# A change to a kernel

A Trainium2 kernel in Tile. Each change is traced through the code before it is run; then its result is given, and at the end why.

## The inputs

From the reference program:

~~~python
kernel_name = 'mk_decoder_preln_d4_seqx_r8_5da453'
~~~

The reference program's inputs, by name, type and shape:

~~~text
x: float32 [32, 128, 128]
ctx_1024: float32 [32, 128, 128]
mask_BxS2_ik0: int32 [32, 128]
mask_BxSxS2_fk0: float32 [32, 128, 128]
L0_attn_in_proj_w: float32 [800, 128]
L0_attn_conv_w: float32 [512, 4]
L0_attn_conv_b: float32 [512]
L0_attn_dt_bias: float32 [32]
L0_attn_A_log: float32 [32]
L0_attn_D_skip: float32 [32]
L0_attn_norm_w: float32 [256]
L0_attn_out_proj_w: float32 [128, 256]
L0_attn_ln_w: float32 [128]
L0_attn_ln_b: float32 [128]
L0_xattn_Wq1: float32 [128, 512]
L0_xattn_Wk1: float32 [128, 512]
L0_xattn_Wv1: float32 [128, 512]
L0_xattn_Wk2: float32 [128, 512]
L0_xattn_Wv2: float32 [128, 512]
L0_xattn_Wo: float32 [512, 128]
L0_xattn_bo: float32 [128]
L0_ffn_gate_w: float32 [16, 128]
L0_ffn_gate_bias: float32 [16]
L0_ffn_Wg: float32 [16, 64, 128]
L0_ffn_Wu: float32 [16, 64, 128]
L0_ffn_Wd: float32 [16, 128, 64]
L0_ffn_Ws_g: float32 [128, 128]
L0_ffn_Ws_u: float32 [128, 128]
L0_ffn_Ws_d: float32 [128, 128]
L1_attn_Wc_down: float32 [128, 64]
L1_attn_Wq_up: float32 [64, 128]
L1_attn_Wkv_up: float32 [64, 16]
L1_attn_Wc_proj: float32 [128, 128]
L1_xattn_Wq: float32 [128, 128]
L1_xattn_bq: float32 [128]
L1_xattn_Wk: float32 [128, 128]
L1_xattn_bk: float32 [128]
L1_xattn_Wv: float32 [128, 128]
L1_xattn_bv: float32 [128]
L1_xattn_Wo: float32 [128, 128]
L1_xattn_bo: float32 [128]
L1_ffn_rw1: float32 [128, 128]
L1_ffn_rb1: float32 [128]
L1_ffn_rw2: float32 [128, 8]
L1_ffn_rb2: float32 [8]
L1_ffn_ew1: float32 [8, 128, 256]
L1_ffn_eb1: float32 [8, 256]
L1_ffn_ew2: float32 [8, 256, 128]
L1_ffn_eb2: float32 [8, 128]
L2_attn_wq: float32 [128, 128]
L2_attn_bq: float32 [128]
L2_attn_wk: float32 [128, 128]
L2_attn_bk: float32 [128]
L2_attn_wv: float32 [128, 128]
L2_attn_bv: float32 [128]
L2_xattn_wq: float32 [128, 128]
L2_xattn_wk: float32 [128, 128]
L2_xattn_wv: float32 [128, 128]
L2_xattn_fc_w: float32 [128, 128]
L2_xattn_fc_b: float32 [128]
L2_xattn_rel_table: float32 [511, 16]
L2_ffn_Wr: float32 [128, 8]
L2_ffn_Wu: float32 [7, 128, 512]
L2_ffn_Wg: float32 [7, 128, 512]
L2_ffn_Wd: float32 [7, 512, 128]
L2_ffn_Wu_s: float32 [128, 512]
L2_ffn_Wg_s: float32 [128, 512]
L2_ffn_Wd_s: float32 [512, 128]
L3_attn_key_param: float32 [1, 32, 128]
L3_attn_Wq: float32 [128, 128]
L3_attn_bq: float32 [128]
L3_attn_Wk: float32 [128, 128]
L3_attn_bk: float32 [128]
L3_attn_Wv: float32 [128, 128]
L3_attn_bv: float32 [128]
L3_attn_Wo: float32 [128, 128]
L3_attn_bo: float32 [128]
L3_xattn_Wout: float32 [128, 128]
L3_xattn_bout: float32 [128]
L3_ffn_weight_q: int8 [128, 128]
L3_ffn_weight_scale: float32 [128]
L3_ffn_bias: float32 [128]
~~~

## The kernel

This version passes the check below. Parts that the changes do not touch are left out, as marked.

~~~python
from contextlib import ExitStack
import numpy as np
import concourse.bacc as bacc
import concourse.bass as bass
import concourse.tile as tile
from concourse import mybir
from concourse.bass_utils import run_bass_kernel_spmd
F32 = mybir.dt.float32
BF16 = mybir.dt.bfloat16
I32 = mybir.dt.int32
I8 = mybir.dt.int8
AF = mybir.ActivationFunctionType
ALU = mybir.AluOpType
AX = mybir.AxisListType
PSUM = bass.MemoryType.PSUM
B, S, D = 32, 128, 128
VALS = 6
CBLS = 4
HALF = B * S // 2
G = 8
J = 4
UNIT = 1536
EPS = 1e-5
NEG = -(2.0**99)
class Columns:
    def __init__(self):
        self.at, self.parts, self.n = {}, [], 0
    def add(self, name, a):
        a = np.asarray(a)
        assert a.ndim == 2 and a.shape[0] <= 128, (name, a.shape)
        self.at[name] = (a.shape[0], self.n, a.shape[1])
        self.parts.append(a)
        self.n += a.shape[1]
    def array(self, rows=128):
        out = np.zeros((rows, self.n), np.float32)
# ... lines 36 to 38 left out
    def view(self, t, name, rows=None):
        r, c, n = self.at[name]
        return t[0 : rows or r, c : c + n]
def constants():
    p = np.arange(128)
    c = Columns()
    c.add("ident", np.eye(128))
    c.add("upper", (p[:, None] <= p[None, :]) * 1.0)
    c.add("ones4", np.broadcast_to(np.repeat(np.eye(4), 8, 1).reshape(1, -1), (128, 128)))
    head = p // 32 * 8 + p % 8
    c.add("spread", (head[:, None] == np.arange(256)[None, :] // 8) * (p[:, None] % 32 // 8 == 1) * 1.0)
    c.add("count", np.broadcast_to(np.arange(40), (128, 40)))
    c.add("row", p[:, None] * 1.0)
    c.add("hm16", (p[:, None] // 8 == np.arange(16)[None, :]) * 1.0)
    c.add("n4", (p[:, None] % 32 // 8 == np.arange(4)[None, :]) * 1.0)
    c.add("m4", (p[:, None] // 32 == np.arange(4)[None, :]) * 1.0)
    k = p % 32
    c.add("means", (p[:, None] // 32 == p[None, :] // 32) * (k[:, None] <= k[None, :]) / (k[None, :] + 1.0))
    c.add("minus", -1.0 * (k[:, None] == 0))
    for e in (4, 8, 16):
# ... lines 59 to 65 stand in the diff
    c.add("causalT", np.where(p[None, :] < p[:, None], NEG, 0.0))
    return c
def split(w):
    n = w.shape[0] // 128
    return w.reshape(n, 128, -1).transpose(1, 0, 2).reshape(128, -1)
def by_slot(w):
    o = np.zeros((w.shape[0], 4, 4, 4, 8), np.float32)
    for n in range(4):
        o[:, n, :, n] = w.reshape(-1, 4, 4, 8)[:, :, n]
    return o.reshape(-1, 512)
def layout(i):
# ... lines 77 to 83 stand in the diff
    first.add("norm_w", split(i["L0_attn_norm_w"][:, None]))
    first.add("D", split(np.repeat(i["L0_attn_D_skip"], 8)[:, None]))
    first.add("flip", np.eye(128)[::-1])
    p, q = np.arange(128), np.arange(64)
    first.add("hm24", (p[:, None] % 8 == np.arange(8)[None, :]) * (p[:, None] % 32 < 24) * 1.0)
# ... lines 89 to 97 stand in the diff
    wide.add("x0_bo", i["L0_xattn_bo"][None])
    rows.add("L3_attn_bv", i["L3_attn_bv"][None])
    for name in ("L2_attn_bv", "L1_ffn_rb2", "L1_xattn_bv", "L1_xattn_bo", "L2_xattn_fc_b", "L3_attn_bo", "L3_xattn_bout"):
        wide.add(name, i[name][None])
    small.add("a1_down", i["L1_attn_Wc_down"])
    small.add("a1_q", i["L1_attn_Wq_up"])
    small.add("a1_k", np.tile(i["L1_attn_Wkv_up"][:, :8], (1, 16)))
# ... lines 105 to 118 left out
    for name in ("L1_xattn_bq", "L2_attn_bq", "L2_attn_bk", "L3_attn_bq", "L3_attn_bk", "L1_ffn_rb1"):
        small.add(name, i[name][:, None])
    small.add("x1_bk", i["L1_xattn_bk"][:, None])
    small.add("f1_eb1", split(i["L1_ffn_eb1"].reshape(-1)[:, None]))
    small.add("f1_eb2", np.tile(i["L1_ffn_eb2"], (3, 1)))
# ... lines 124 to 129 left out
    units = []
    def unit(*parts):
        n = sum(a.shape[1] for a in parts)
        units.append(np.concatenate([*parts, np.zeros((128, UNIT - n), np.float32)], 1))
    unit(i["L0_xattn_Wq1"], i["L0_xattn_Wk1"], i["L0_xattn_Wk2"])
    unit(i["L0_xattn_Wv1"], i["L0_xattn_Wv2"], split(i["L0_xattn_Wo"]))
    unit(i["L0_ffn_Wg"].transpose(2, 0, 1).reshape(128, 1024))
    unit(i["L0_ffn_Wu"].transpose(2, 0, 1).reshape(128, 1024))
    unit(split(i["L0_ffn_Wd"].transpose(0, 2, 1).reshape(1024, 128)))
    up = i["L1_ffn_ew1"].transpose(1, 0, 2).reshape(128, 2048)
    down = split(i["L1_ffn_ew2"].reshape(2048, 128))
    unit(up[:, :1024])
    unit(up[:, 1024:], down[:, :512])
    unit(down[:, 512:])
    shared = (i["L2_ffn_Wu_s"], i["L2_ffn_Wg_s"], split(i["L2_ffn_Wd_s"]))
    unit(*shared)
    experts = [(i["L2_ffn_Wu"][e], i["L2_ffn_Wg"][e], split(i["L2_ffn_Wd"][e])) for e in range(7)] + [shared]
    experts = np.concatenate([np.concatenate(parts, 1) for parts in experts], 0)
    return first, small, wide, rows, np.concatenate(units, 1), experts
class Ordered:
    def __init__(self, tc, engine):
        self.tc, self.engine, self.kept, self.last, self.made = tc, engine, False, None, None
    def keep(self, kept):
        self.kept, self.last = kept, None
    def __getattr__(self, name):
        f = getattr(self.engine, name)
        def call(*args, **kwargs):
            d = self.made = f(*args, **kwargs)
            if self.kept:
                if self.last is not None:
                    info = mybir.DependencyInfo(mybir.DependencyClass.NoSync, mybir.DependencyReason.DATA)
                    self.tc.add_manual_dep(d.ins, self.last.name, info, reason="the order of the program")
                if "dma" not in name:
                    self.last = d.ins
            return d
        return call
def program(ctx, tc, cols, x, ctxt, mask, drop, dfirst, dsmall, dwide, drows, dunits, dexperts, dconst, drel, dwq, out):
    nc = tc.nc
    V, A, T = (Ordered(tc, engine) for engine in (nc.vector, nc.scalar, nc.tensor))
    P, SY = Ordered(tc, nc.gpsimd), nc.sync
    cfirst, csmall, cwide, crows, cconst = cols
    const = ctx.enter_context(tc.tile_pool(name="const", bufs=1))
    units = ctx.enter_context(tc.tile_pool(name="units", bufs=4))
    big = ctx.enter_context(tc.tile_pool(name="big", bufs=1))
    mid = ctx.enter_context(tc.tile_pool(name="mid", bufs=1))
    sm = ctx.enter_context(tc.tile_pool(name="sm", bufs=4))
    dram = ctx.enter_context(tc.tile_pool(name="dram", bufs=1, space=bass.MemoryType.DRAM))
    pp = ctx.enter_context(tc.tile_pool(name="pp", bufs=2, space=PSUM))
    def ps(shape=(128, 512), dtype=F32):
        return pp.tile(list(shape), dtype, tag="ps", name="ps", bufs=2)
# ... lines 180 to 187 left out
    def gmid(shape=(128, 512), dtype=F32):
        return mid.tile(list(shape), dtype, tag="gmid", name="gmid", bufs=10)
    def bmid(shape=(128, 512)):
        return mid.tile(list(shape), F32, tag="bmid", name="bmid", bufs=5)
    def small(*shape):
        n = int(np.prod(shape))
        return sm.tile([128, *shape], F32, tag=f"s{n}", name="s", bufs=4 if n < 128 else 2)
    def follow(*engines):
        for e in (V, A, T, P):
            e.keep(e in engines)
    def mm(o, lhsT, rhs, start=True, stop=True):
        T.matmul(o, lhsT=lhsT, rhs=rhs, start=start, stop=stop)
    def turn_over(o, t):
        T.transpose(o, t, ident)
    def flat(t):
        return t.rearrange("p a b -> p (a b)")
    def bc(ap, axis, n):
        ap = ap.unsqueeze(axis)
        shape = list(ap.shape)
        shape[axis] = n
        return ap.to_broadcast(shape)
    turn = [0]
    def evac(o, p):
        turn[0] ^= 1
        if turn[0]:
            A.copy(o, p)
        else:
            V.tensor_copy(o, p)
# ... lines 216 to 236 stand in the diff
    W = {n: csmall.view(ws, n) for n in csmall.at}
    U = {}
    def load_units(*which):
        for u in which:
            t = units.tile([128, UNIT], F32, tag="unit", name=f"u{u}")
            SY.dma_start(out=t, in_=dunits[:, u * UNIT : (u + 1) * UNIT])
            U[u] = t
    ones1 = K["ones"][0:1, :]
    ones4 = K["ones4"]
    onesb = const.tile([128, 128], BF16, name="onesb")
    V.memset(onesb, 1.0)
    identb = const.tile([128, 128], BF16, name="identb")
# ... lines 249 to 256 stand in the diff
    wq8 = const.tile([128, 32], I32, name="wq8")
    wq = const.tile([128, 128], BF16, name="wq")
    def load_ctx(i):
        t = gmid((128, J, D))
        SY.dma_start(out=t, in_=ctxt[i * J : i * J + J].rearrange("b s d -> s b d"))
        return t
# ... lines 263 to 268 left out
    def norm(src, o, by=None, by2=None):
# ... lines 270 to 279 left out
        P.tensor_tensor(rs, rs, K["nhalf"], ALU.pow)
# ... lines 281 to 284 left out
    def norm_act(src, o):
# ... lines 286 to 291 left out
        P.tensor_tensor(rs, rs, K["nhalf"], ALU.pow)
        yield
        V.scalar_tensor_tensor(sh, mv[:, :, 0], -1.0, rs, ALU.mult, ALU.mult)
        for j in range(J):
            A.activation(o[:, j, :], src[:, j, :], AF.Identity, bias=sh[:, j : j + 1], scale=rs[:, j : j + 1])
        yield
    def layernorm_act(i):
        xn = mid.tile([128, J, D], F32, tag="xn", name="xn", bufs=2)
        steps = norm_act(xg[i], xn)
        next(steps)
        yield
        next(steps)
        xnT = mid.tile([128, 512], F32, tag="xnT", name="xnT", bufs=2)
        transposed(xn, xnT, A.copy)
        yield xnT
    def layernorm(i, xn=None, xnT=None):
        if xn is None:
            xn = mid.tile([128, J, D], F32, tag="xn", name="xn", bufs=2)
            xnT = mid.tile([128, 512], F32, tag="xnT", name="xnT", bufs=2)
        norm(xg[i], xn)
        transposed(xn, xnT, A.copy)
        return xn, xnT
    def normed(i):
        xn = mid.tile([128, J, D], F32, tag="xn", name="xn", bufs=2)
# ... lines 316 to 321 left out
        P.tensor_tensor(rs, rs, K["nhalf"], ALU.pow)
# ... lines 323 to 337 left out
    def first_k_steps(v, e, k, sel, n):
        tile_of = bmid if n * e * e <= 512 else bbig
# ... lines 340 to 365 left out
        tiles = [sm.tile([128, J, 128], BF16, tag="cbl", name="wparts", bufs=CBLS) for _ in range(2)]
# ... lines 367 to 384 left out
    def expand_keys(w, src, bias=None):
# ... lines 386 to 404 left out
        held, probs, turned, outs, ahead = {}, {}, {}, {}, {}
# ... lines 406 to 511 left out
    def attention16_turned(*layers):
        held, shifts, turned, sums, outs, ahead = {}, {}, {}, {}, {}, {}
        groups = len(layers) * G
        last = groups * J
# ... lines 516 to 539 left out
        def probabilities(n):
            g, j = n // J, n % J
            _, scale, _, _, _, extra, bias = layers[g // G]
# ... lines 543 to 614 left out
        def go_round(n, others, then):
            g, j = n // J, n % J
            if n + 2 < last:
# ... lines 618 to 625 left out
            if n >= last - 6:
                next(then, None)
            if n < last:
                weighted(n, 0)
            if n + 1 < last:
                probabilities(n + 1)
            if n < last:
                weighted(n, 1)
            if n + 2 < last:
# ... lines 635 to 638 left out
            next(others, None)
# ... lines 640 to 647 left out
    def linearT(w, src, bias=None, scale=1.0):
        p = ps()
        mm(p, w, src)
        o = gmid()
        if bias is not None:
            A.activation(o, p, AF.Identity, bias=bias, scale=scale)
        else:
            A.mul(o, p, scale)
        return o
    def head_values(src, w, bv):
        p, f = ps((128, J, 128)), bmid((128, J, 128))
        for j in range(J):
            mm(p[:, j], src[:, j * 128 : (j + 1) * 128], w)
        A.copy(f, p)
        tiles = []
        for j in range(J):
            v, fj = values_tile(), f[:, j].rearrange("p (r n e) -> p r n e", r=4, n=4)
            if bv is None:
                P.tensor_copy(diagonal(v), fj)
            else:
                P.tensor_tensor(diagonal(v), fj, bv.rearrange("p (r n e) -> p r n e", r=4, n=4), ALU.add)
            tiles.append(v)
# ... lines 670 to 716 stand in the diff
            p, z, t = ps((128, J, 128)), mid.tile([128, J, 128], F32, tag="val", name="z", bufs=VALS), bmid((128, J, 128))
            mm(flat(p), W0["zd"][:, b * 128 : b * 128 + 128], norms[g])
            A.copy(z, p)
            A.activation(t, z, AF.Tanh, scale=0.5)
            yield
            V.scalar_tensor_tensor(z, t, 1.0, z, ALU.add, ALU.mult)
            zs[g, b] = z
            yield
        def normalize(src, o):
            st, mv, kinds = small(J, 6), small(J, 2), small(4, J)
            rs, sh, more = (kinds[:, k] for k in range(3))
# ... lines 728 to 732 left out
            P.tensor_tensor(rs, rs, K["nhalf"], ALU.pow)
            yield
            V.scalar_tensor_tensor(sh, mv[:, :, 0], -1.0, rs, ALU.mult, ALU.mult)
            V.tensor_scalar(more, rs, 1.0, None, ALU.add)
            yield
            for j in range(J):
                A.activation(o[:, j, :], src[:, j, :], AF.Identity, bias=sh[:, j : j + 1], scale=rs[:, j : j + 1])
            yield
            for j in range(J):
                A.activation(src[:, j, :], src[:, j, :], AF.Identity, bias=sh[:, j : j + 1], scale=more[:, j : j + 1])
        def entry(g):
            xn = mid.tile([128, J, D], F32, tag="xn", name="xn", bufs=2)
            steps = normalize(xg[g], xn)
            for _ in range(3):
                next(steps)
                yield
            norms[g] = transposed(xn, mid.tile([128, 512], F32, tag="xnT", name="xnT", bufs=2), A.copy)
            yield
            next(steps, None)
            P.tensor_tensor(xg[g], xg[g], bc(WW["m_ln_b"], 1, J), ALU.add)
            yield
        def decays(g):
            xnT, side = norms[g], sides[g % 2]
# ... lines 756 to 758 left out
            for j in range(J):
                mm(p[:, j], xnT[:, j * 128 : (j + 1) * 128], W0["zd"][:, 256:288])
            V.tensor_tensor(dt, p, bc(WW["m_dt_bias"], 1, J), ALU.add)
            yield
            A.activation(dt, dt, AF.Tanh, scale=0.5)
            yield
            V.tensor_scalar(dt, dt, 0.0495, 0.0505, ALU.mult, ALU.add)
            V.tensor_tensor(dA, dt, bc(na, 1, J), ALU.mult)
            V.tensor_scalar(dt, dt, 1.0 / 16, None, ALU.mult)
            dA4 = dA.rearrange("p j (r n) -> p j r n", r=4)
            V.tensor_scalar(side[:, :, 0, :, 16:24], dA4, -1.0, None, ALU.mult)
            V.tensor_copy(side[0:64, :, 1, :, 0:8], dA4[0:64])
            V.tensor_copy(side[64:128, :, 1, :, 8:16], dA4[64:128])
            yield
            p = ps((64, J, 32))
            mm(p.rearrange("p j h -> p (j h)"), W0["past64"], dA[0:64].rearrange("p j h -> p (j h)"))
            A.activation(dte[0:64], p, AF.Exp)
# ... lines 776 to 779 left out
        def first(n):
            i, j = n // J, n % J
            side, B, C = sides[i % 2], convs[i, 2], convs[i, 3]
            dt, dte = dts[i]
            xt, xd, xe, right = xts[n % 2], xds[n % 3], xes[n % 3], rights[n % 2]
            p = ps((128, 320))
            left, edge = (side[:, j, k].rearrange("p r c -> p (r c)") for k in range(2))
            mm(p[:, 256:320], edge, W0["fold64"])
            mm(p[:, 128:256], left, W0["upper64"])
# ... lines 789 to 792 left out
            cbl = sm.tile([128, 384], F32, tag="cbl", name="cbl", bufs=CBLS)
            A.copy(cbl[:, 0:320], p)
            A.activation(cbl[:, 320:384], p[:, 256:320], AF.Exp)
            P.tensor_tensor(right, bc(cbl[:, 256:320], 1, 8), bc(W0["hm24"], 2, 64), ALU.mult)
            p = ps((128, 256))
            for c in range(2):
                turn_over(p[:, c * 128 : (c + 1) * 128], convs[i, c][:, j, :])
            A.copy(xt, p)
            P.tensor_tensor(diagonal(xd), xt.rearrange("p (a n e) -> p a n e", a=8, n=4),
# ... lines 802 to 816 stand in the diff
            for h in range(2):
# ... lines 818 to 824 stand in the diff
            if j == 0:
                sums[i] = [acc((128, 2, J, 64)) for _ in range(2)]
                offs[i] = gmid((128, 2, J, 64))
            for b in range(2):
                for k in range(4):
                    for r in range(4):
                        for ch in range(2):
                            rows = slice(64 * ch, 64 * ch + 64)
                            mm(sums[i][ch][32 * r : 32 * r + 32, b, j], flat(xd[rows, 4 * b + r, k]), m[rows, 16 * b + 4 * r + k],
                               k == 0, k == 3)
            p = ps((128, 2, 2, 64))
            for b in range(2):
                mm(p[:, 0, b], xe[:, 128 * b : 128 * b + 128], cbl[0:64, 64:128])
            for b in range(2):
                mm(p[:, 1, b], K["spread"][:, 128 * b : 128 * b + 128], cbl[:, 320:384])
            A.copy(cbl[:, 128:384], p.rearrange("p s b q -> p (s b q)"))
# ... lines 841 to 848 stand in the diff
                    at = slice(64 * ch, 64 * ch + 64)
                    V.scalar_tensor_tensor(y[:, :, at], convs[g, b][:, :, at], W0["D"][:, b : b + 1], sums[g][ch][:, b], ALU.mult, ALU.add)
# ... lines 851 to 871 stand in the diff
                mm(msp[:, j : j + 1], sq[0][:, j], K["ones"][:, 0:1])
            st, mv, rs = small(J, 6), small(J, 2), small(J)
            V.tensor_scalar(rs, msp, EPS / 256, EPS * 1e-5, ALU.mult, ALU.add)
            for j in range(J):
                V.bn_stats(st[:, j, :], ln[:, j, :])
            for j in range(J):
                V.bn_aggr(mv[:, j, :], st[:, j, :])
            V.tensor_tensor(rs, mv[:, :, 1], rs, ALU.add)
            P.tensor_tensor(rs, rs, K["nhalf"], ALU.pow)
            yield
            for j in range(J):
                V.scalar_tensor_tensor(ln[:, j, :], ln[:, j, :], rs[:, j : j + 1], WW["m_ln_w"], ALU.mult, ALU.mult)
            V.tensor_tensor(xg[g], xg[g], ln, ALU.add)
            yield
        def go(what, g, *more):
            if 0 <= g < G:
                key = what, g, *more
                if key not in late:
# ... lines 890 to 943 stand in the diff
            elif j == 2:
# ... lines 945 to 959 stand in the diff
            if 0 <= n + 1 < G * J:
                weighted(n + 1, 0)
            if 0 <= n < G * J:
                third(n)
# ... lines 964 to 985 stand in the diff
        next(lead)
        go(joined, G - 1)
        next(lead)
        go(joined, G - 1)
        follow()
        return late[joined, G - 1]
    def layer1():
        ua, ub = U[0], U[1]
        ctxs, normal, sources, keys, queries, values, probs, outs, heads = ({} for _ in range(9))
        def prepare(i, step):
# ... lines 996 to 998 left out
            else:
                transposed(ctxs.pop(i), ctxT[i], A.copy)
                sources[i] = turned_over(normal.pop(i))
                P.tensor_tensor(xg[i], xg[i], bc(WW["x0_bo"], 1, J), ALU.add)
        def project_in(n):
# ... lines 1004 to 1007 left out
            q, k = gmid((128, 4, 128)), keys[n // 2][:, n % 2]
            for w, src, o, copy in ((0, sources[i], q, A.copy), (1, sources[i], k[:, :, 0:128], V.tensor_copy),
                                    (2, ctxT[i], k[:, :, 128:256], A.copy)):
# ... lines 1011 to 1013 left out
                copy(o, p)
# ... lines 1015 to 1022 left out
        def scores(n, c2):
# ... lines 1024 to 1033 left out
            V.tensor_reduce(m, s.rearrange("p h c k -> p (h c) k"), AX.X, ALU.max)
            V.tensor_scalar(m, m, -0.125, None, ALU.mult)
            def exponentials():
                for half in range(2):
                    for k in range(2):
                        h = 4 * c2 + 2 * k + half
                        A.activation(pr[:, h, :], s[:, half, k, :], AF.Exp, bias=m[:, 2 * half + k : 2 * half + k + 1], scale=0.125,
# ... lines 1041 to 1077 left out
        last = G * J
# ... lines 1079 to 1138 left out
    def layer2():
# ... lines 1140 to 1187 left out
        def group(i, cwT, pick, then):
            xnT = heads.pop(i)[0]
            oT = acc()
            def up(c):
                block = slice(c * 128, (c + 1) * 128)
# ... lines 1193 to 1205 left out
            for c in range(9):
                block = slice(c * 128, (c + 1) * 128)
# ... lines 1208 to 1213 left out
                if c > 1 and i + 1 == G:
                    next(then, None)
# ... lines 1216 to 1220 left out
    def layer3():
        pasts = []
        for name in ("causal", "causalT"):
            rows, past = gmid((128, 4, 128)), sm.tile([128, 4, 128], BF16, tag="cbl", name="past", bufs=CBLS)
            _, at, n = cconst.at[name]
            for r in range(4):
                SY.dma_start(out=rows[32 * r : 32 * r + 32], in_=dconst[:, at : at + n].rearrange("(a p) k -> p a k", p=32))
            V.tensor_copy(past, rows)
            pasts.append(past)
        def corners(past, r):
            at = slice(32 * r, 32 * r + 32)
            return [(slice(32 * a, 32 * a + 32), identb[at, at], bc(past[at, a], 1, 4)) for a in range(4)]
        def before(i, h):
# ... lines 1234 to 1238 left out
            mm(p[0:64, :], W["a1_down"], xnT)
            lat = gmid((64, 512))
            A.copy(lat, p[0:64, :])
            def late():
                h["kT"] = linearT(W["a1_k"], lat)
                h["q"] = linearT(W["a1_q"], lat)
                h["k"], h["qx"] = gbig((128, 4, 512)), bbig((128, 4, 512))
                for n in range(4):
                    P.tensor_scalar(h["k"][:, n, :], h["kT"], K["n4"][:, n : n + 1], None, ALU.mult)
# ... lines 1248 to 1252 left out
            for n in range(4):
                V.tensor_scalar(h["qx"][:, n, :], h["q"], K["n4"][:, n : n + 1], None, ALU.mult)
# ... lines 1255 to 1257 left out
            for j in range(J):
                mm(pv[:, j, :], lat[:, j * 128 : (j + 1) * 128], W["a1_v"])
            A.copy(f, pv)
            P.tensor_copy(diagonal(v)[:, 0:J], bc(f, 2, 4))
            h["v"] = lambda j, r, n: flat(v[:, j, n])
        return before, 8**-0.5, lambda i, j, r: corners(pasts[0], r), W["a1_o"], None, lambda r: corners(pasts[1], r), None
    def layer4():
        masks = {}
        mi32, mb32 = small(128).bitcast(I32)[0:B], small(64).bitcast(BF16)[0:B]
        SY.dma_start(out=mi32, in_=mask)
        V.tensor_scalar(mb32, mi32, 0.0, -1e20, ALU.is_equal, ALU.mult)
# ... lines 1269 to 1276 stand in the diff
            yield
            mb = masks[i] = gmid((128, J * S), BF16)
            V.tensor_scalar(mb, mi, 0.0, -1e20, ALU.is_equal, ALU.mult)
            xnT = turned_over(xn)
            yield
            h["k"] = expand_keys(W["x1_Wk"], ctxT[i], W["x1_bk"])
            yield
            h["q"] = linearT(W["x1_Wq"], xnT, W["L1_xattn_bq"], 8**-0.5)
            yield
            h["v"] = head_values(ctxT[i], W["x1_Wv"], WW["L1_xattn_bv"])
# ... lines 1287 to 1289 left out
        return before, 1.0, extra, W["x1_Wo"], WW["L1_xattn_bo"], None, lambda i, j: hidden[:, i * J + j : i * J + j + 1]
    def layer5():
        heads = {}
        def front(i):
# ... lines 1294 to 1296 left out
            else:
                xn = mid.tile([128, J, D], F32, tag="xn", name="xn", bufs=2)
# ... lines 1299 to 1304 left out
            mm(p, W["f1_rw1"], xnT)
            hT = gmid()
            if i == 0:
                t = bmid()
                A.activation(hT, p, AF.Identity, bias=W["L1_ffn_rb1"])
                A.activation(t, hT, AF.Tanh, scale=0.5)
                yield
                V.scalar_tensor_tensor(hT, t, 1.0, hT, ALU.add, ALU.mult)
            else:
                A.activation(hT, p, AF.Silu, bias=W["L1_ffn_rb1"])
            lg = ps((128, J, 8))
            for j in range(J):
                mm(lg[:, j, :], hT[:, j * 128 : (j + 1) * 128], W["f1_rw2"])
            l, m = small(J, 8), small(J)
            V.scalar_tensor_tensor(l, lg, 1.0 if i else 0.5, bc(WW["L1_ffn_rb2"], 1, J), ALU.mult, ALU.add)
            yield
            sel = first_k(l, 8, 2)
            V.tensor_reduce(m, l, AX.X, ALU.max)
            V.tensor_tensor(l, l, bc(m, 2, 8), ALU.subtract)
            A.activation(l, l, AF.Exp)
            V.tensor_tensor(sel, sel, l, ALU.mult)
            V.tensor_reduce(m, sel, AX.X, ALU.add)
# ... lines 1327 to 1331 left out
        def setup():
            pick = picks(8)
            eb2 = W["f1_eb2"]
# ... lines 1335 to 1441 left out
        SY.dma_start(out=rel, in_=bass.AP(drel.tensor, 0, [[1, 128], [255, 16], [1, 128]]))
# ... lines 1443 to 1452 left out
    def layer8(side):
        N = G // 2
        TOKENS = (256, 128)[side]
        TILES = (HALF + 7 * (TOKENS - 1)) // TOKENS
        E = D + 1
        xs = dram.tile([TILES * TOKENS + HALF, E], F32, name=f"xs{side}", tag=f"xs{side}")
        ys = dram.tile([HALF + TILES * TOKENS, D], F32, name=f"ys{side}", tag=f"ys{side}")
        xs_rows = xs[0 : TILES * TOKENS].rearrange("(p n) e -> p n e", p=128)
        rows = TILES * TOKENS // 128
# ... lines 1462 to 1479 left out
        xnTs, sums, ins, mids, norms, blocks, got = {}, {}, {}, {}, {}, {}, {}
# ... lines 1481 to 1492 left out
            P.tensor_tensor(rs, rs, K["nhalf"], ALU.pow)
# ... lines 1494 to 1531 left out
        def place():
# ... lines 1533 to 1551 left out
            first = small(8)
# ... lines 1553 to 1579 left out
        def shared_up(i, c):
            block = slice(c * 128, (c + 1) * 128)
# ... lines 1582 to 1605 left out
            w = units.tile([128, UNIT], F32, tag="unit", name="we")
# ... lines 1607 to 1611 left out
            xt = sm.tile([128, half, E], F32, tag="cbl", name="xt", bufs=CBLS)
            SY.dma_start(out=xt, in_=xs[t * TOKENS : t * TOKENS + TOKENS].rearrange("(a p) e -> p a e", p=128))
            at = sm.tile([128, half], I32, tag="at", name="at", bufs=8)
            P.tensor_copy(at, xt[:, :, D].bitcast(I32))
            ins[t] = ins[t], xt, at
        def up(t):
# ... lines 1618 to 1624 left out
            for c2 in range(2):
                pa = two((128, 2, 2, TOKENS))
                for part in range(2):
                    for c in range(2):
                        block = slice(part * 512 + (2 * c2 + c) * 128, part * 512 + (2 * c2 + c) * 128 + 128)
# ... lines 1630 to 1657 left out
        def pieces():
            xTs, pas, hs, ps_x, ps_y, ats = {}, {}, {}, {}, {}, {}
            def early(k):
# ... lines 1661 to 1725 left out
            def weights():
                shared8[side] = units.tile([128, UNIT], F32, tag="unit", name="u8")
                SY.dma_start(out=shared8[side], in_=dunits[:, 8 * UNIT : 9 * UNIT])
# ... lines 1729 to 1766 left out
        ready, gate, route, place, send, shared, load, rows, up, down, collect, TILES, _ = layer8(0)
# ... lines 1768 to 1833 left out
        beside.append([lambda i=i: collect(i) for i in range(N)])
        beside.extend(pieces())
    def layer9():
# ... lines 1837 to 1850 left out
        zs, ordered = {}, {}
# ... lines 1852 to 1948 left out
        first, rest, later = beside
        total = len(rest)
        done = {}
        def one_more(between=()):
            early, late = rest.pop(0)
# ... lines 1954 to 1968 left out
        def go(key):
            f, i = key
            if key not in done:
                done[key] = f(i)
            next(done[key], None)
# ... lines 1974 to 1985 left out
        for slot, (i, n, todo) in enumerate(schedule):
# ... lines 1987 to 2013 left out
    def layer10(i):
        E = P if i < G - 1 else V
        c, dm = load_ctx(i), gmid((128, J, D))
        SY.dma_start(out=dm, in_=drop[i * J : i * J + J].rearrange("b q k -> q b k"))
# ... lines 2018 to 2034 left out
        for half in range(2):
            for j in (2 * half, 2 * half + 1):
                A.activation(pr[:, j], s[:, j], AF.Exp, bias=m[:, j : j + 1], scale=1.0 / 32, accum_out=den[:, j : j + 1])
# ... lines 2038 to 2041 left out
        prT = bmid()
        transposed(pr, prT, A.copy)
# ... lines 2044 to 2048 left out
        yT = gmid()
        A.copy(yT, o)
        yield
        p = ps((128, J, 128))
        for j in range(J):
            mm(p[:, j, :], yT[:, j * 128 : (j + 1) * 128], W["x3_W"])
# ... lines 2055 to 2057 left out
    def layer11(i):
        rnd = 1.5 * 2.0**23
        E = P if i < G - 1 else V
        xn = mid.tile([128, J, D], F32, tag="xn", name="xn", bufs=2)
        steps = norm_act(xg[i], xn)
        next(steps)
        yield
        next(steps)
        P.tensor_tensor(xg[i], xg[i], bc(WW["qbias"], 1, J), ALU.add)
        yield
        am, inv = small(J), small(J)
        V.tensor_reduce(am, xn, AX.X, ALU.max, apply_absolute_value=True)
# ... lines 2070 to 2072 left out
        q = bmid((128, J, D))
# ... lines 2074 to 2078 left out
        for j in range(J):
            T.transpose(t[:, j * 128 : (j + 1) * 128], q[:, j, :], ident)
        qT = gmid((128, 512), BF16)
# ... lines 2082 to 2084 left out
        o = bmid((128, J, D))
        for j in range(J):
            mm(p[:, j, :], qT[:, j * 128 : (j + 1) * 128], wq)
        yield
        for j in range(J):
            V.scalar_tensor_tensor(o[:, j, :], p[:, j, :], am[:, j : j + 1], WW["qscale"], ALU.mult, ALU.mult)
        V.tensor_tensor(xg[i], xg[i], o, ALU.add)
        SY.dma_start(out=out[i * J : i * J + J].rearrange("b s d -> s b d"), in_=xg[i])
        yield
    load_units(0, 1, 2, 3, 4)
    SY.dma_start(out=wq8, in_=dwq)
    lead1, run1 = layer1()
    rest0 = layer0(lead1)
    load_units(5)
    lead2, run2 = layer2()
    run1(rest0, lead2)
    load_units(6, 7)
    lead3, run3 = attention16_turned(layer3(), layer4())
    run2(lead3)
    lead5, run5, last6 = layer5()
    run3(iter(()), lead5)
    load_units(8)
    bias7, layer = layer7()
# ... lines 2108 to 2112 left out
def kernel(**inputs):
    i = {k: np.asarray(v) for k, v in inputs.items()}
    first, small, wide, rows, units, experts = layout(i)
    const = constants()
    arrays = {
# ... lines 2118 to 2121 left out
        "first": first.array(),
        "small": small.array(),
        "wide": wide.array(1),
        "rows": rows.array(1),
        "units": units,
        "experts": experts,
        "const": const.array(),
        "rel": i["L2_xattn_rel_table"][128:383].T,
        "wq": np.ascontiguousarray(i["L3_ffn_weight_q"].T).view(np.int32),
# ... lines 2131 to 2133 left out
    for name, a in arrays.items():
        a = np.ascontiguousarray(a)
        sent[f"in_{name}"] = a
        args.append(nc.dram_tensor(f"in_{name}", a.shape, mybir.dt.from_np(a.dtype), kind="ExternalInput").ap())
    args.append(nc.dram_tensor("out", (B, S, D), F32, kind="ExternalOutput").ap())
    with tile.TileContext(nc) as tc, ExitStack() as ctx:
        program(ctx, tc, (first, small, wide, rows, const), *args)
    r = run_bass_kernel_spmd(nc, [sent], core_ids=[0])
    return r.results[0]["out"]
~~~

## The check

Each version is built for the chip and then run in the instruction-level simulator with its race detector on. The run must end, and the outputs must be finite and agree with the reference within bounds. A version can fail by a data race, a semaphore race, a deadlock, NaN or inf, wrong values, a read of memory that it has not written, or a refusal by the build. The simulator fills memory that was never written with NaN and refuses most reads of bytes that still belong to an earlier tile. Tile gives a tile its slot at its first write; tiles of one tag take their slots in the order in which the code first writes them, while other ready work may be reordered; a deadlock over slots is found when the kernel is built.

## Change 1, to the kernel above

~~~diff
--- before.py
+++ after.py
@@ -59,7 +59,6 @@
         i = np.arange(e)
         c.add(f"tri{e}", np.broadcast_to(((i[None, :] < i[:, None]) * 1.0).reshape(1, -1), (128, e * e)))
     c.add("ones", np.ones((128, 128)))
-    c.add("nhalf", np.full((128, 4), -0.5))
     c.add("pick16", (p[:, None] % 16 == 4 * (p[:, None] // 32) + np.arange(4)[None, :]) * 1.0)
     c.kept = c.n
     c.add("causal", np.where(p[None, :] > p[:, None], NEG, 0.0))
@@ -77,7 +76,7 @@
     first, small, rows, wide = Columns(), Columns(), Columns(), Columns()
     w = i["L0_attn_in_proj_w"].T
     first.add("zd", np.concatenate([w[:, :256], w[:, 768:]], 1))
-    first.add("xbc", w[:, 256:768])
+    first.add("xbc", split(i["L0_attn_in_proj_w"][256:768]))
     first.add("out", split(i["L0_attn_out_proj_w"].T))
     first.add("cw", split(i["L0_attn_conv_w"]))
     first.add("cb", split(i["L0_attn_conv_b"][:, None]))
@@ -89,9 +88,10 @@
     first.add("upper64", (p[:, None] <= p[None, :]) * (p[:, None] // 64 == p[None, :] // 64) * 1.0)
     first.add("fold64", (p[:, None] % 64 <= q[None, :]) * 1.0)
     first.add("past64", (q[:, None] > q[None, :]) * 1.0)
-    first.add("acausal", np.where(q[None, :] < p[:, None] % 64, NEG, 0.0))
+    first.add("seen", (q[None, :] >= p[:, None] % 64) * 1.0)
     for name in ("A_log", "dt_bias", "ln_w", "ln_b"):
         wide.add("m_" + name, i["L0_attn_" + name][None])
+    wide.early = wide.n
     wide.add("gate_bias", i["L0_ffn_gate_bias"][None])
     wide.add("qscale", i["L3_ffn_weight_scale"][None])
     wide.add("qbias", i["L3_ffn_bias"][None])
@@ -216,21 +216,26 @@
     cs = const.tile([128, cconst.kept], F32, name="cs")
     K = {n: cconst.view(cs, n) for n in cconst.at if cconst.at[n][1] < cconst.kept}
     ident = K["ident"]
+    K["nhalf"] = const.tile([128, 4], F32, name="nhalf")
+    P.memset(K["nhalf"], -0.5)
     xg = []
     for i in range(G):
         t = const.tile([128, J, D], F32, name=f"x{i}")
         SY.dma_start(out=t, in_=x[i * J : i * J + J].rearrange("b s d -> s b d"))
         xg.append(t)
         if i == 0:
-            SY.dma_start(out=cs, in_=dconst[:, 0 : cconst.kept])
+            SY.dma_start(out=ident, in_=dconst[:, 0:128])
+            SY.dma_start(out=cs[:, 128:], in_=dconst[:, 128 : cconst.kept])
             w0 = units.tile([128, cfirst.n], F32, tag="unit", name="w0")
             A.dma_start(out=w0, in_=dfirst)
             ww = const.tile([128, cwide.n], F32, name="ww")
-            A.dma_start(out=ww, in_=dwide.to_broadcast([128, cwide.n]))
-            wr = const.tile([1, crows.n], F32, name="wr")
-            A.dma_start(out=wr, in_=drows)
+            A.dma_start(out=ww[:, 0 : cwide.early], in_=dwide[:, 0 : cwide.early].to_broadcast([128, cwide.early]))
+    taps = units.tile([128, UNIT], F32, tag="unit", name="taps")
+    SY.dma_start(out=ww[:, cwide.early :], in_=dwide[:, cwide.early :].to_broadcast([128, cwide.n - cwide.early]))
+    wr = const.tile([1, crows.n], F32, name="wr")
+    SY.dma_start(out=wr, in_=drows)
     ws = const.tile([128, csmall.n], F32, name="ws")
-    A.dma_start(out=ws, in_=dsmall)
+    SY.dma_start(out=ws, in_=dsmall)
     W0 = {n: cfirst.view(w0, n) for n in cfirst.at}
     WW = {n: cwide.view(ww, n, 128) for n in cwide.at}
     WR = {n: crows.view(wr, n) for n in crows.at}
@@ -249,8 +254,6 @@
     V.tensor_copy(identb, ident)
     pick16 = const.tile([128, 4], BF16, name="pick16")
     V.tensor_copy(pick16, K["pick16"])
-    acausal = const.tile([128, 64], BF16, name="acausal")
-    V.tensor_copy(acausal, W0["acausal"])
     flip = const.tile([128, 128], BF16, name="flip")
     V.tensor_copy(flip, W0["flip"])
     ctxT = [const.tile([128, 512], F32, name=f"ctxT{i}") for i in range(G)]
@@ -670,47 +673,53 @@
         return lambda j, r, n: flat(tiles[j][:, r, n])
     def layer0(lead):
         na = const.tile([128, 32], F32, name="na")
-        A.activation(na, WW["m_A_log"], AF.Exp)
-        V.tensor_scalar(na, na, -1.0, None, ALU.mult)
-        for b in range(2):
-            mean, block = small(1), W0["out"][:, b * 128 : b * 128 + 128]
-            V.tensor_scalar(block, block, W0["norm_w"][:, b : b + 1], None, ALU.mult)
-            V.tensor_reduce(mean, block, AX.X, ALU.add)
-            V.tensor_scalar(mean, mean, -1.0 / 128, None, ALU.mult)
-            V.tensor_scalar(block, block, mean[:, 0:1], None, ALU.add)
-        V.tensor_scalar(W0["D"], W0["D"], 0.25, None, ALU.mult)
+        def weights():
+            A.activation(na, WW["m_A_log"], AF.Exp)
+            V.tensor_scalar(na, na, -1.0, None, ALU.mult)
+            yield
+            for b in range(2):
+                mean, block = small(1), W0["out"][:, b * 128 : b * 128 + 128]
+                V.tensor_scalar(block, block, W0["norm_w"][:, b : b + 1], None, ALU.mult)
+                V.tensor_reduce(mean, block, AX.X, ALU.add)
+                V.tensor_scalar(mean, mean, -1.0 / 128, None, ALU.mult)
+                V.tensor_scalar(block, block, mean[:, 0:1], None, ALU.add)
+            V.tensor_scalar(W0["D"], W0["D"], 0.25, None, ALU.mult)
+            yield
+        def tap(c, k):
+            return W0["xbc"][:, c * 128 : c * 128 + 128] if k == 3 else taps[:, c * 384 + k * 128 : c * 384 + k * 128 + 128]
+        def make_taps(c):
+            d, p = bmid((128, 4, 128)), ps((128, 4, 128))
+            V.tensor_tensor(d, bc(ident, 1, 4), bc(W0["cw"][:, 4 * c : 4 * c + 4], 2, 128), ALU.mult)
+            mm(flat(p), W0["xbc"][:, c * 128 : c * 128 + 128], flat(d))
+            A.copy(taps[:, c * 384 : c * 384 + 384], p[:, 0:3].rearrange("p k c -> p (k c)"))
+            V.tensor_copy(tap(c, 3), p[:, 3])
         kept = [gbig((128, 2, 1024)) for _ in range(3)]
         more = bbig()
-        for t in (*kept[0:2], more):
-            P.memset(t, 0.0)
-        sides = []
-        for n in range(2):
-            t = kept[0][:, n].rearrange("p (j s r c) -> p j s r c", j=J, s=2, r=4)
-            for token, side, at in ((0, 0, 0), (64, 0, 8), (0, 1, 16)):
-                one = bc(bc(ident[:, token : token + 1], 1, J), 2, 4)
-                P.tensor_copy(t[:, :, side, :, at : at + 8], one.to_broadcast([128, J, 4, 8]))
-            sides.append(t)
+        sides = [kept[0][:, n].rearrange("p (j s r c) -> p j s r c", j=J, s=2, r=4) for n in range(2)]
+        def fill():
+            for t in (*kept[0:2], more):
+                P.memset(t, 0.0)
+            for t in sides:
+                for token, side, at in ((0, 0, 0), (64, 0, 8), (0, 1, 16)):
+                    one = bc(bc(ident[:, token : token + 1], 1, J), 2, 4)
+                    P.tensor_copy(t[:, :, side, :, at : at + 8], one.to_broadcast([128, J, 4, 8]))
         xds = [t.rearrange("p (a n m e) -> p a n m e", a=8, n=4, m=4) for t in (kept[1][:, 0], kept[1][:, 1], more[:, 0:1024])]
         rights = [kept[2][:, n, 0:512].rearrange("p (a k) -> p a k", a=8) for n in range(2)]
         xts = [kept[2][:, n, 512:768] for n in range(2)]
         xes = [t[0:64] for t in (kept[2][:, 0, 768:1024], kept[2][:, 1, 768:1024], more[:, 1024:1280])]
         norms, zs, convs, dts, fronts, mids, sums, offs, outs, late = {}, {}, {}, {}, {}, {}, {}, {}, {}, {}
         def conv(g, c):
-            p, x = ps((128, J, 128)), bmid((128, J, 128))
-            mm(flat(p), W0["xbc"][:, c * 128 : (c + 1) * 128], norms[g])
-            A.copy(x, p)
-            yield
-            o = gmid((128, J, 128))
-            w = W0["cw"][:, 4 * c : 4 * c + 4]
-            A.activation(o, x, AF.Identity, bias=W0["cb"][:, c : c + 1], scale=w[:, 3:4])
-            yield
-            for k in range(2, -1, -1):
+            p, o = ps((128, J, 128)), gmid((128, J, 128))
+            x = norms[g].rearrange("p (j s) -> p j s", j=J)
+            for k in range(3, -1, -1):
                 d = 3 - k
-                V.scalar_tensor_tensor(o[:, :, d:], x[:, :, 0 : 128 - d], w[:, k : k + 1], o[:, :, d:], ALU.mult, ALU.add)
-            yield
-            A.activation(x, o, AF.Tanh, scale=0.5)
-            yield
-            V.scalar_tensor_tensor(o, x, 1.0, o, ALU.add, ALU.mult)
+                mm(p[:, :, d:], tap(c, k), x[:, :, 0 : 128 - d], k == 3, k == 0)
+            A.activation(o, p, AF.Identity, bias=W0["cb"][:, c : c + 1])
+            yield
+            t = bmid((128, J, 128))
+            A.activation(t, o, AF.Tanh, scale=0.5)
+            yield
+            V.scalar_tensor_tensor(o, t, 1.0, o, ALU.add, ALU.mult)
             convs[g, c] = o
             yield
         def gate(g, b):
@@ -802,15 +811,14 @@
                             bc(dt[:, j, :].rearrange("p (a n) -> p a n", a=8), 3, 8), ALU.mult)
             P.tensor_tensor(xe.rearrange("p (h e) -> p h e", e=8), xt[0:64].rearrange("p (h e) -> p h e", e=8),
                             bc(dte[0:64, j, :], 2, 8), ALU.mult)
+            P.tensor_tensor(cbl[:, 0:64], cbl[:, 0:64], W0["seen"], ALU.mult)
             fronts[n] = xd, xe, cbl, right
         def second(n):
             _, _, cbl, right = fronts[n]
             segs = [two((128, 2, 8, 64)) for _ in range(2)]
             for r in range(4):
-                mm(segs[r // 2][:, r % 2], identb, bc(acausal, 1, 8), True, False)
-            for r in range(4):
                 rows = slice(32 * r, 32 * r + 24)
-                mm(segs[r // 2][:, r % 2], cbl[rows, 128:256], right[rows], False, True)
+                mm(segs[r // 2][:, r % 2], cbl[rows, 128:256], right[rows])
             mids[n] = bbig((128, 2, 16, 64)), segs
         def exponentials(n):
             m, segs = mids[n]
@@ -818,7 +826,7 @@
                 A.activation(m[:, h], segs[h].rearrange("p r a q -> p (r a) q"), AF.Exp)
         def weighted(n, h):
             m = mids[n][0]
-            V.tensor_tensor(m[:, h], m[:, h], bc(fronts[n][2][:, 0:64], 1, 16), ALU.mult)
+            V.scalar_tensor_tensor(m[:, h], m[:, h], 1.0, bc(fronts[n][2][:, 0:64], 1, 16), ALU.min, ALU.mult)
         def third(n):
             i, j = n // J, n % J
             (xd, xe, cbl, _), m = fronts.pop(n), mids.pop(n)[0].rearrange("p s h q -> p (s h) q")
@@ -841,8 +849,8 @@
             both = cbl[:, 128:384].rearrange("p (s b q) -> p s b q", s=2, b=2)
             V.tensor_tensor(offs[i][:, :, j], both[:, 0], both[:, 1], ALU.mult)
         def joined(g):
-            ys, sq = [], []
-            tile_of = gmid if g == G - 1 else bmid
+            last, ys, sq = g == G - 1, [], []
+            tile_of = gmid if last else bmid
             for b in range(2):
                 y = tile_of((128, J, 128))
                 for ch in (1, 0):
@@ -851,21 +859,25 @@
                 ys.append(y)
             for b, y in enumerate(ys):
                 V.tensor_tensor(y[:, :, 64:128], y[:, :, 64:128], offs[g][:, b], ALU.add)
-                V.tensor_tensor(y, y, zs.pop((g, b)), ALU.mult)
-            yield
-            for y in ys:
+            if not last:
+                yield
+            for b, y in enumerate(ys):
+                z = zs[g, b]
+                V.tensor_tensor(z, y, z, ALU.mult)
+            yield
+            for b in range(2):
                 q = tile_of((128, J, 128))
-                A.activation(q, y, AF.Square)
+                A.activation(q, zs[g, b], AF.Square)
                 sq.append(q)
             P.tensor_tensor(sq[0], sq[0], sq[1], ALU.add)
             yield
             op = ps((128, J, 128))
             for j in range(J):
                 for b in range(2):
-                    mm(op[:, j], ys[b][:, j], W0["out"][:, b * 128 : b * 128 + 128], b == 0, b == 1)
+                    mm(op[:, j], zs[g, b][:, j], W0["out"][:, b * 128 : b * 128 + 128], b == 0, b == 1)
             ln = tile_of((128, J, 128))
             A.copy(ln, op)
-            if g < G - 1:
+            if not last:
                 yield
             msp = ps((128, J))
             for j in range(J):
@@ -890,54 +902,56 @@
                     late[key] = what(g, *more)
                 next(late[key], None)
         follow(T, A, V)
+        P.keep(True)
+        prepared = weights()
         go(entry, 0)
         go(entry, 0)
         go(entry, 0)
-        go(entry, 1)
+        fill()
+        make_taps(2)
         go(entry, 0)
+        make_taps(3)
+        next(prepared)
+        go(conv, 0, 2)
         go(decays, 0)
+        make_taps(0)
+        go(conv, 0, 3)
         go(conv, 0, 2)
         go(entry, 1)
+        make_taps(1)
         go(decays, 0)
-        go(conv, 0, 2)
+        go(conv, 0, 0)
         go(conv, 0, 3)
         go(conv, 0, 2)
+        go(decays, 0)
+        go(conv, 0, 1)
+        go(conv, 0, 0)
         go(conv, 0, 3)
         go(entry, 1)
-        go(conv, 0, 2)
-        go(conv, 0, 3)
-        go(conv, 0, 0)
-        go(conv, 0, 2)
-        go(conv, 0, 0)
         go(decays, 0)
-        go(conv, 0, 3)
+        go(conv, 0, 1)
         go(conv, 0, 0)
         go(entry, 1)
-        go(conv, 0, 3)
-        go(entry, 0)
-        go(decays, 0)
-        go(conv, 0, 1)
-        go(conv, 0, 1)
-        go(conv, 0, 0)
         go(conv, 0, 1)
         go(decays, 0)
-        go(conv, 0, 0)
-        go(conv, 0, 1)
-        go(conv, 0, 1)
         go(entry, 1)
+        next(prepared)
+        go(entry, 0)
+        P.keep(False)
         for n in range(-2, G * J):
             i, j = n // J, n % J
             convs_now = [(1, 2)] if n == -2 else [(1, 3), (1, 0)] if n == -1 else [(i + 1, 1) if j == 0 else (i + 2, (2, 3, 0)[j - 1])]
             def go_conv():
                 for g, c in convs_now:
                     go(conv, g, c)
+            if j == 0:
+                go(joined, i - 1)
             go_conv()
             if 0 <= n + 2 < G * J:
                 first(n + 2)
             go_conv()
             if j == 0:
                 go(decays, i + 1)
-                go(joined, i - 1)
                 go(gate, i, 0)
             elif j == 1:
                 go(joined, i - 1)
@@ -945,15 +959,17 @@
                 go(decays, i + 2)
                 go(decays, i + 2)
                 go(entry, i + 3)
+                go(joined, i - 1)
             elif j == 3:
                 go(gate, i + 1, 1)
                 go(entry, i + 3)
+                go(joined, i - 1)
             if 0 <= n + 1 < G * J:
                 second(n + 1)
             go_conv()
             if 0 <= n + 1 < G * J:
                 exponentials(n + 1)
-            if j == 0:
+            if j == 1:
                 go(joined, i - 1)
             elif j == 3:
                 go(entry, i + 3)
@@ -964,22 +980,18 @@
             if 0 <= n + 1 < G * J:
                 weighted(n + 1, 1)
             if j == 0:
-                go(joined, i - 1)
                 go(entry, i + 2)
-                go_conv()
             elif j == 1:
-                go_conv()
-                go(joined, i - 1)
                 go(entry, i + 2)
             elif j == 2:
                 go(decays, i + 2)
                 go(gate, i + 1, 1)
-                go_conv()
             elif j == 3:
                 go(gate, i + 1, 0)
-                go_conv()
                 go(decays, i + 2)
-            go_conv()
+                go(joined, i - 1)
+            if n == -1:
+                go(entry, 1)
             if n >= G * J - 5:
                 next(lead)
         go(joined, G - 1)
@@ -1269,8 +1281,9 @@
         p, hidden = ps((128, B)), const.tile([128, B], F32, name="hidden")
         mm(p, mb32, identb[0:B, 0:B])
         V.tensor_copy(hidden, p)
-        V.tensor_scalar(W["L1_xattn_bq"], W["L1_xattn_bq"], 8**-0.5, None, ALU.mult)
         def before(i, h):
+            if i == 0:
+                V.tensor_scalar(W["L1_xattn_bq"], W["L1_xattn_bq"], 8**-0.5, None, ALU.mult)
             mi = gmid((128, J * S), I32)
             SY.dma_start(out=mi, in_=mask[i * J : i * J + J].rearrange("b s -> (b s)").unsqueeze(0).to_broadcast([128, J * S]))
             xn = normed(i)
~~~

### Trace

1. Hunks in order.
- `nhalf` leaves the constants; later columns shift by 4, all looked up by name.
- `xbc` becomes the untransposed weight, `split` to [128, 512].
- `acausal` becomes the 0/1 mask `seen`; `wide.early` is added.
- `nhalf` by `P.memset`; `cs` and `ww` load in two DMAs; `taps` is new in tag "unit"; `wr`, `ws` move to `SY`.
- The bf16 `acausal` tile is removed.
- `weights`, `tap`, `make_taps`, `fill`; `conv` becomes four PSUM matmuls (tags ps, bmid, gmid).
- `cbl[:, 0:64]` is multiplied by `seen`; the mask matmuls go; `weighted` uses min then mult.
- `joined` writes into `zs` (tag "val"); yields move.
- Prologue and loop schedule are rewritten.
- The `bq` scaling moves into `before` at `i == 0`.

2. Loads. `ident` is columns 0:128 and `cs[:, 128:]` covers the rest; the two `ww` DMAs meet at `cwide.early`. `K["nhalf"]` is [128, 4], as J = 4 needs. Nothing is left unwritten. The `bq` scaling runs once, ahead of `linearT` in the same `before(0)`.

3. Tag "unit", bufs=4. Does `taps` starve it? First writes in code order: `w0`, u0 to u4 (`load_units(0, 1, 2, 3, 4)`), then `taps` in `make_taps(2)`. If slots went in that order, `w0`, u0, u1, u2 would fill all four, u3 would wait for `w0` (read through layer 0), and `taps` would come after u4. Layer 0 needs `taps`, so this would be a cycle.

4. Testing step 3. The slot is given at the first write, not at `tile()`, and tiles of one tag are first written in the order in which the code writes them. `taps = units.tile(...)` stands early, but no write accompanies it: the next line is the DMA into `ww`. `load_units(0, 1, 2, 3, 4)` is traced before `layer1()` and `layer0(lead1)`. The printed lines of `layer1` define closures, and `taps` is written only in `make_taps`: `A.copy(taps[:, c * 384 : c * 384 + 384], ...)`. The order is therefore w0, u0, u1, u2, u3, u4, taps.

5. Slots by hand.
- Slot 0 is `w0`, slot 1 u0, slot 2 u1, slot 3 u2.
- u3 needs a release. `w0` is read until the last `joined` (`W0["out"]`, `W0["D"]`).
- u0 and u1 are `ua, ub` in `layer1`, whose `sources[i]` come from `xg[i]` after `V.tensor_tensor(xg[g], xg[g], ln, ALU.add)` in layer 0.
- u2 holds `L0_ffn_Wg`, used in layer 2.
- In the passing version u3 takes `w0`'s slot after layer 0 and u4 takes u0's or u1's after layer 1, with no cycle.
- Now `taps` is the seventh tile. It needs a free slot and comes after u4.
- `conv` reads `tap(c, k)` for k = 2, 1, 0 from `taps`. `first`, `third` and `joined` need `convs`.
- `w0` is released only after `joined(7)`, which depends on `conv`, which depends on `taps`.
- Even with `taps` placed ahead of u3 and u4, the four slots are held by w0, u0, u1 and u2, and none is released without `conv`. The query projection of layer 1 reads `ua` on `sources[i]`, derived from `xg[i]` after layer 0. The readers of `ub` and U[2] are left out; the values and `Wo` in u1 and the gate weights in u2 serve layers that follow layer 0.
The cycle is taps → free slot → release of w0 or u0 → conv → taps, and a slot deadlock is found when the kernel is built.

6. Taps, values. `d[p, k, m] = ident[p, m] * cw[p, 4c+k]`. `mm` gives `p[dd, k, m] = xbc[m, dd] * cw[m, k]`, which is the transposed, scaled weight with N = 512, one bank. `taps` takes 4 × 384 = 1536 = UNIT columns. `V.tensor_copy(tap(c, 3), p[:, 3])` overwrites block c of `xbc` after its matmul has read it, a tracked write-after-read. ScalarE and VectorE read one bank; the Trainium skill, "PSUM — Partial Sum Buffer", counts that as a collision if concurrent, and Tile serializes same-bank pairs of two engines within one tile.

7. Conv accumulation. k = 3 has d = 0, `start=True`, and covers the whole bank. For k = 2, 1, 0, `p[:, :, d:]` accumulates `x[:, :, 0:128-d]` on bits already set, 508, 504 and 500 columns. This matches the old shifts, and the bias is added once.

8. Mask. With the additive mask gone, `exp` of a segment sum above the diagonal is positive in exponent. `dt` is at most 0.1 and runs over 64 tokens, so overflow needs `dt` near that bound and an `exp(A_log)` of about 14 or more; `min(·, 1.0)` caps the finite values at 1 before the multiply by the zeroed `cbl[:, 0:64]`. Visible entries have exponent ≤ 0, so the min leaves them. Each `segs` half [8, 64] fp32 is one full bank with its own start. No fault follows here.

9. Step counts. `conv` now has three yields, and `convs[g, c]` is set on the third call.
- Prologue: (0,2), (0,3), (0,0) and (0,1) each get three calls.
- Loop: three `go_conv()` per trip remain. At n = -2, `conv(1,2)` completes. At n = 0, (1,1) has only one call before `first(2)`, which uses group 0, and `first(4)` at n = 2 finds it complete.
- `make_taps(c)` precedes `go(conv, 0, c)` for every c.
- `entry(0)` gets four calls before `decays`, so `norms[0]` is set, and the fifth comes at the end.
- `entry(1)` gets four in the prologue and the fifth at n = -1.
- `next(prepared)` sets `na` before the third `decays` step, and the second call scales `out` and `D` before `joined(0)`.
- `fill()` is traced before `side` is written.

10. `joined` for g < 7 has six segments. The printed calls are j=0 once, j=1 twice, j=2 once, j=3 twice, which makes six. For g = 7 there are four segments. Two trailing calls are printed between `next(lead)` lines and one before, and the remaining steps are returned as `late[joined, G - 1]`. `zs` now lives until the fourth segment (j = 2 of the next group). Live z tiles then are (g,0), (g,1), (g+1,0), (g+1,1) and (g+2,1), which is five of `VALS = 6`. That fits.

11. Weighing. The numerics, banks and generator counts of steps 6 to 10 close. The slot cycle of steps 4 and 5 holds on every schedule, because four tiles of tag "unit" are written first and their release depends on `conv`, which needs `taps`. It arises at build time, before any run. The remaining doubt lies in the unseen readers of u1 and u2 and in how far the scheduler may delay the `load_units` DMAs, which the stated write order for one tag does not allow. The forecast is a deadlock over the "unit" slots.

Verdict before the run: it deadlocks (chance of passing: 12 in 100).

### Result

The version deadlocked.

~~~text
DeadlockException: Deadlock detected!
Tile u3_130 (needed by I-131, InstDMACopy from kernel.py::247) is waiting for a slot of tag 'unit' of pool 'units' (bufs=4); all of that tag's slots are held by u0_124, u1_126, u2_128, w0_82.
If the tiles on a line above must be live at the same time, raise bufs= for their tag or give some of them another tag.
  line 2152, in kernel: with tile.TileContext(nc) as tc, ExitStack() as ctx:
~~~

## Trying a fix

Step 5 found this cycle. The message shows u3 waiting, with w0, u0, u1 and u2 holding all four slots, so `taps` never gets its turn. This repair lets `taps` be first written fourth, so u2, u3 and u4 must be loaded after `layer0(lead1)`.

~~~diff
--- before.py
+++ after.py
@@ -2105,9 +2105,9 @@
         SY.dma_start(out=out[i * J : i * J + J].rearrange("b s d -> s b d"), in_=xg[i])
         yield
-    load_units(0, 1, 2, 3, 4)
+    load_units(0, 1)
     SY.dma_start(out=wq8, in_=dwq)
     lead1, run1 = layer1()
     rest0 = layer0(lead1)
-    load_units(5)
+    load_units(2, 3, 4, 5)
     lead2, run2 = layer2()
     run1(rest0, lead2)
~~~

The first writes become w0, u0, u1, taps, u2, u3, u4, u5, so `make_taps` finds the fourth slot free. `taps` releases its slot after the last `conv` in layer 0 has read it and `w0` after layer 0, two slots for u2 and u3; u4 still needs u0 or u1, as before. The risks are a left-out read of `U[2]` inside layer 1's setup or layer 0, and a fault in the tighter gmid, bmid or val counts that the build had not reached. Step 10's hand count of val fits, so a pass is likely. Chance of passing: 80 in 100.

The patched version passed the check.

The run confirms that no cycle over the "unit" slots remains and that steps 6 to 10's code passes; it was not run on a chip. The patch cures the fault for the check and gives up u2's early load, which now waits for a slot that layer 0 releases. The "must be loaded after `layer0(lead1)`" of the try is too strong: a first write of `taps` ahead of those loads would also take the fourth slot.

## Why change 1 failed

The check's rule decides the case: a slot is given at the first write, and tiles of one tag are first written in code order. `taps = units.tile(...)` comes with no write, so it reserves nothing.

In the passing kernel `conv` took its weights from `w0` alone, so layer 0 could end and free that slot for u3 under the same `load_units(0, 1, 2, 3, 4)` line.

On a chip. The build stops while the instructions are being ordered, so no program exists and nothing reaches a chip.

The trace in hindsight. Steps 4 and 5 decided it, and the patched version bears them out.

Step 10 is false in its list of live z tiles: "(g,0), (g,1), (g+1,0), (g+1,1) and (g+2,1)". At j = 2 of group g+1, `go(joined, i - 1)` comes before `go(gate, i + 1, 1)`, so (g+2,1) is not yet written. The printed calls give four live tiles, not five. Its "Two trailing calls are printed between `next(lead)` lines" is also inexact: one stands between the two lines and one after the second; the total of three holds.

The result settles step 11's doubts: u1 and u2 stay held, and the `load_units` DMAs were not delayed behind `taps`. Step 5 rested in part on left-out readers of `ub` and U[2]. Step 10's count of six `joined` calls can be read from the printed schedule and holds.

To carry over. When a change adds a tile to a tag that has few slots, list the tag's tiles by first write in code order, not by `tile()` call. Then check whether the tiles that fill the slots first can be released without the new tile.
